# Conditional-weight selection moved from per-pair DRAM loads to an SBUF table read by the Scalar engine, with the first pair's tensor work reordered

A Trainium2 kernel in raw Bass, reviewed for correctness before it was run.

## The reference

~~~python
import numpy as np
import jax
import jax.numpy as jnp
def _softmax(x, axis=-1):
    return jax.nn.softmax(x, axis=axis)
def _gelu(x):
    return jax.nn.gelu(x, approximate=True)
def _silu(x):
    return jax.nn.silu(x)
def _sigmoid(x):
    return jax.nn.sigmoid(x)
def _layernorm(x, axis=-1, eps=1e-05):
    m = jnp.mean(x, axis=axis, keepdims=True)
    v = jnp.var(x, axis=axis, keepdims=True)
    return (x - m) / jnp.sqrt(v + eps)
def _scatter_add(tgt, idx, src, axis=0):
    return tgt.at[idx].add(src)
def _segment_sum(src, seg, n):
    return jax.ops.segment_sum(src, seg, n)
kernel_name = 'mk_adaln_ffn_d1_seqx_r4_237bf5'
def setup_inputs(seed: int=0):
    np.random.seed(seed)
    _w = jnp.asarray
    def _rec_inputs():
        import jax
        import jax.numpy as jnp
        _rk = jax.random.key(seed)
        x = -7.109e-05 + 0.9999 * jax.random.normal(jax.random.fold_in(_rk, 1), (128, 64, 1024), jnp.float32)
        _lenS = 64 - jax.random.randint(jax.random.fold_in(_rk, 7), (128,), 0, max(1, 64 // 4) + 1, jnp.int32)
        _lenS2 = 64 - jax.random.randint(jax.random.fold_in(_rk, 8), (128,), 0, max(1, 64 // 4) + 1, jnp.int32)
        itok_B_0_15 = jax.random.randint(jax.random.fold_in(_rk, 11), (128,), 0, 16, jnp.int32)
        return (x, itok_B_0_15)
    x, itok_B_0_15 = _rec_inputs()
    def _L0_cond_setup():
        import jax, jax.numpy as jnp
        import numpy as np
        B, C, T = (64, 64, 1024)
        S, D = (16, 64)
        key = jax.random.key(seed)
        k1, k2, k3 = jax.random.split(key, 3)
        x = jax.random.normal(k1, (B, C, T), dtype=jnp.float32)
        condition = jax.random.randint(k2, (B,), 0, S, dtype=jnp.int64)
        bound = float(np.sqrt(6.0 / C))
        weights = jax.random.uniform(k3, (S, C, D), dtype=jnp.float32, minval=-bound, maxval=bound)
        return {'x': x, 'condition': condition, 'weights': weights}
    _L0_cond_all = _L0_cond_setup()
    _L0_cond_in = {k: v for k, v in _L0_cond_all.items() if k in ('weights',)}
    del _L0_cond_all
    def _L0_ffn_setup():
        import jax, jax.numpy as jnp
        import numpy as np
        B, S, IN, OUT = (4, 512, 1024, 1024)
        key = jax.random.key(seed)
        k_x, k_w, k_s, k_b = jax.random.split(key, 4)
        x = jax.random.normal(k_x, (B, S, IN), dtype=jnp.float16)
        w_q = jax.random.randint(k_w, (IN, OUT), -128, 128, dtype=jnp.int32).astype(jnp.int8)
        scale = (jax.random.uniform(k_s, (OUT,), dtype=jnp.float32) * 0.02 + 0.001).astype(jnp.float16)
        bias = jax.random.normal(k_b, (OUT,), dtype=jnp.float16)
        return {'x': x, 'w_q': w_q, 'scale': scale, 'bias': bias}
    _L0_ffn_all = _L0_ffn_setup()
    _L0_ffn_in = {k: v for k, v in _L0_ffn_all.items() if k in ('w_q', 'scale', 'bias')}
    del _L0_ffn_all
    return {'x': x, 'itok_B_0_15': itok_B_0_15, 'L0_cond_weights': _L0_cond_in['weights'], 'L0_ffn_w_q': _L0_ffn_in['w_q'], 'L0_ffn_scale': _L0_ffn_in['scale'], 'L0_ffn_bias': _L0_ffn_in['bias']}
def reference(x, itok_B_0_15, L0_cond_weights, L0_ffn_w_q, L0_ffn_scale, L0_ffn_bias):
    import jax
    import jax.numpy as jnp
    def _L0_cond_ref(x, condition, weights):
        import jax, jax.numpy as jnp
        import numpy as np
        B, C, T = (64, 64, 1024)
        S, D = (16, 64)
        W = weights[condition]
        return jnp.einsum('bct,bcd->bdt', x, W)
    def _L0_ffn_ref(x, w_q, scale, bias):
        import jax, jax.numpy as jnp
        import numpy as np
        B, S, IN, OUT = (4, 512, 1024, 1024)
        w = w_q.astype(jnp.float16) * scale[None, :]
        out = jnp.einsum('bsi,io->bso', x, w)
        return out + bias
    x = x + _L0_ffn_ref(_L0_cond_ref(x, itok_B_0_15, L0_cond_weights), L0_ffn_w_q, L0_ffn_scale, L0_ffn_bias)
    return x
_drawn_inputs = setup_inputs
def setup_inputs(seed=0):
    import zlib
    import numpy as np
    out = dict(_drawn_inputs(seed))
    spreads = {}
    factors = {}
    for name, (base, spread) in spreads.items():
        noise = np.random.default_rng([zlib.crc32(name.encode()), seed]).standard_normal(out[name].shape)
        drawn = base * np.exp(spread * noise) if base else spread * noise
        out[name] = jnp.asarray(drawn.astype(out[name].dtype))
    for name, factor in factors.items():
        out[name] = (out[name] * factor).astype(out[name].dtype)
    return out
~~~

## The kernel before

This version passed the check below.

~~~python
import concourse.bass as bass
from concourse import mybir
from contextlib import ExitStack
def cond_ffn_residual(
    nc: bass.Bass,
    x: bass.AP,
    cond: bass.AP,
    cond_w: bass.AP,
    w_q_words: bass.AP,
    scale: bass.AP,
    bias: bass.AP,
    out: bass.AP,
):
    fp32 = mybir.dt.float32
    fp32r = mybir.dt.float32r
    fp16 = mybir.dt.float16
    int8 = mybir.dt.int8
    int32 = mybir.dt.int32
    ALU = mybir.AluOpType
    ACT = mybir.ActivationFunctionType
    P = 128
    B, C, T = x.shape
    S, _, D = cond_w.shape
    O = bias.shape[0]
    BP = P // C
    PAIRS = B // BP
    KT = T // P
    NH = 512
    HALVES = O // NH
    KQ = NH // P
    YB = KT // KQ
    SLOTS = 4
    ROUNDS = PAIRS // SLOTS
    WG = 2
    YS = 2
    DMA = 16
    x_pairs = x.rearrange("(n b) c t -> n (b c) t", b=BP)
    out_pairs = out.rearrange("(n b) d o -> n (b d) o", b=BP)
    wq_tiles = w_q_words.rearrange("(k p) o -> p k o", p=P)
    cond_w_rows = cond_w.rearrange("s c d -> (s c) d")
    ctx = ExitStack()
    with ctx:
        def sb(name, shape, dt):
            return ctx.enter_context(nc.sbuf_tensor(name, shape, dt))
        def pb(name, shape, dt):
            return ctx.enter_context(nc.psum_tensor(name, shape, dt))
        def sem(name):
            return ctx.enter_context(nc.semaphore(name))
        cond_sb = sb("cond_sb", [1, B], int32)
        wq_words = sb("wq_words", [P, KT, O // 4], int32)
        wq_sb = wq_words[:, :, :].bitcast(int8)
        wq16 = sb("wq16", [P, KT, O], fp16)
        w16 = sb("w16", [P, KT, O], fp16)
        w = sb("w", [P, KT, O], fp32r)
        scale_bc = sb("scale_bc", [P, O], fp16)
        bias_bc = sb("bias_bc", [P, O], fp16)
        xs = [sb(f"xs{s}", [P, T], fp32) for s in range(SLOTS)]
        cw = [sb(f"cw{s}", [P, BP * D], fp32) for s in range(SLOTS)]
        res = [sb(f"res{s}", [P, O], fp32) for s in range(SLOTS)]
        y_hi = [sb(f"y_hi{s}", [P, KT, P], fp32r) for s in range(YS)]
        y_lo = [sb(f"y_lo{s}", [P, KT, P], fp32r) for s in range(YS)]
        y_ps = [pb(f"y_ps{q}", [P, KQ, P], fp32) for q in range(YB)]
        z_ps = [[pb(f"z_ps{s}_{h}", [P, NH], fp32) for h in range(HALVES)] for s in range(YS)]
        s_cond = sem("cond_loaded")
        s_scale = sem("scale_loaded")
        s_bias = sem("bias_loaded")
        s_wq = [sem(f"wq_loaded{g}") for g in range(KT // WG)]
        s_wq16 = sem("wq16_ready")
        s_w16 = sem("w16_ready")
        s_w_even = sem("w_even_ready")
        s_w_odd = sem("w_odd_ready")
        s_x = [sem(f"x_loaded{s}") for s in range(SLOTS)]
        s_cw = [sem(f"cw_loaded{s}") for s in range(SLOTS)]
        s_zero = sem("cw_zeroed")
        s_y = sem("y_bank_done")
        s_yhi = sem("y_hi_ready")
        s_ylo = sem("y_lo_ready")
        s_z = sem("z_half_done")
        s_xb = sem("x_plus_bias_ready")
        s_res = sem("result_half_ready")
        s_tail = sem("last_pair_stored")
        s_out = [sem(f"out_stored{s}") for s in range(SLOTS)]
        block = ctx.enter_context(nc.Block())
        def rounds(eng, body):
            body(0, True, False)
            with eng.Fori(1, ROUNDS - 1) as r:
                body(r, False, False)
            body(ROUNDS - 1, False, True)
        @block.sync
        def _(sp):
            sp.dma_start(cond_sb[:, :], cond.rearrange("(a b) -> a b", a=1)).then_inc(s_cond, DMA)
            def load(pair, s):
                sp.dma_start(xs[s][:, :], x_pairs[bass.ds(pair, 1), :, :].rearrange("a p t -> (a p) t")
                             ).then_inc(s_x[s], DMA)
                for b in range(BP):
                    c = sp.value_load(cond_sb[0:1, bass.ds(pair * BP + b, 1)], min_val=0, max_val=S - 1)
                    sp.dma_start(cw[s][b * C:(b + 1) * C, b * D:(b + 1) * D],
                                 cond_w_rows[bass.ds(c * C, C), :]).then_inc(s_cw[s], DMA)
            sp.dma_start(xs[0][:, :], x_pairs[0, :, :]).then_inc(s_x[0], DMA)
            sp.wait_ge(s_cond, DMA)
            sp.wait_ge(s_zero, SLOTS)
            for b in range(BP):
                c = sp.value_load(cond_sb[0:1, b:b + 1], min_val=0, max_val=S - 1)
                sp.dma_start(cw[0][b * C:(b + 1) * C, b * D:(b + 1) * D],
                             cond_w_rows[bass.ds(c * C, C), :]).then_inc(s_cw[0], DMA)
            sp.wait_ge(s_wq[-1], DMA)
            for s in range(1, SLOTS):
                load(s, s)
            def body(r, first, last):
                for s in range(SLOTS):
                    pair = r * SLOTS + s
                    if not last:
                        sp.wait_ge(s_y, YB * (pair + 1))
                        sp.wait_ge(s_xb, pair + 1)
                        load(pair + SLOTS, s)
                    if last and s == SLOTS - 1:
                        for h in range(HALVES):
                            sp.wait_ge(s_res, HALVES * pair + h + 1)
                            o = slice(h * NH, (h + 1) * NH)
                            sp.dma_start(out_pairs[pair, :, o], res[s][:, o]).then_inc(s_tail, DMA)
                    else:
                        sp.wait_ge(s_res, HALVES * (pair + 1))
                        sp.dma_start(out_pairs[bass.ds(pair, 1), :, :].rearrange("a p o -> (a p) o"),
                                     res[s][:, :]).then_inc(s_out[s], DMA)
            rounds(sp, body)
            for s in range(SLOTS - 1):
                sp.wait_ge(s_out[s], DMA * ROUNDS)
            sp.wait_ge(s_out[SLOTS - 1], DMA * (ROUNDS - 1))
            sp.wait_ge(s_tail, DMA * HALVES)
        @block.gpsimd
        def _(pool):
            for k in range(1, KT, 2):
                pool.wait_ge(s_w16, k + 1)
                nc.gpsimd.tensor_copy(w[:, k, :], w16[:, k, :]).then_inc(s_w_odd, 1)
            pool.wait_ge(s_bias, DMA)
            def body(r, first, last):
                for s in range(SLOTS):
                    pair = r * SLOTS + s
                    pool.wait_ge(s_x[s], DMA * (r + 1))
                    if not first:
                        pool.wait_ge(s_out[s], DMA * r)
                    nc.gpsimd.tensor_tensor(res[s][:, :], xs[s][:, :], bias_bc[:, :], ALU.add
                                            ).then_inc(s_xb, 1)
            rounds(pool, body)
        @block.scalar
        def _(act):
            act.dma_start(scale_bc[:, :], scale.rearrange("(a o) -> a o", a=1).to_broadcast([P, O])
                          ).then_inc(s_scale, DMA)
            for g in range(KT // WG):
                act.dma_start(wq_words[:, g * WG:(g + 1) * WG, :], wq_tiles[:, g * WG:(g + 1) * WG, :]
                              ).then_inc(s_wq[g], DMA)
            act.dma_start(bias_bc[:, :], bias.rearrange("(a o) -> a o", a=1).to_broadcast([P, O])
                          ).then_inc(s_bias, DMA)
            for k in range(KT):
                act.wait_ge(s_wq[k // WG], DMA)
                nc.scalar.activation(wq16[:, k, :], wq_sb[:, k, :], ACT.Copy).then_inc(s_wq16, 1)
            def body(r, first, last):
                for s in range(SLOTS):
                    pair = r * SLOTS + s
                    if not first or s >= YS:
                        act.wait_ge(s_z, HALVES * (pair - YS + 1))
                    for q in range(YB):
                        act.wait_ge(s_y, YB * pair + q + 1)
                        nc.scalar.activation(y_hi[s % YS][:, q * KQ:(q + 1) * KQ, :], y_ps[q][:, :, :], ACT.Copy
                                             ).then_inc(s_yhi, 1)
            rounds(act, body)
        @block.vector
        def _(dve):
            for s in range(SLOTS):
                nc.vector.memset(cw[s][:, :], 0.0).then_inc(s_zero, 1)
            dve.wait_ge(s_scale, DMA)
            for k in range(KT):
                dve.wait_ge(s_wq16, k + 1)
                nc.vector.tensor_tensor(w16[:, k, :], wq16[:, k, :], scale_bc[:, :], ALU.mult
                                        ).then_inc(s_w16, 1)
                if k % 2 == 0:
                    dve.wait_ge(s_w16, k + 1)
                    nc.vector.tensor_copy(w[:, k, :], w16[:, k, :]).then_inc(s_w_even, 1)
            def split(pair, s, first):
                if not (first and s < YS):
                    dve.wait_ge(s_z, HALVES * (pair - YS + 1))
                for q in range(YB):
                    dve.wait_ge(s_yhi, YB * pair + q + 1)
                    ks = slice(q * KQ, (q + 1) * KQ)
                    nc.vector.tensor_tensor(y_lo[s % YS][:, ks, :], y_ps[q][:, :, :],
                                            y_hi[s % YS][:, ks, :].bitcast(fp32), ALU.subtract
                                            ).then_inc(s_ylo, 1)
            split(0, 0, True)
            def body(r, first, last):
                for s in range(SLOTS):
                    pair = r * SLOTS + s
                    if not (last and s == SLOTS - 1):
                        split(pair + 1, (s + 1) % SLOTS, first and s < SLOTS - 1)
                    dve.wait_ge(s_xb, pair + 1)
                    for h in range(HALVES):
                        dve.wait_ge(s_z, HALVES * pair + h + 1)
                        nc.vector.tensor_tensor(res[s][:, h * NH:(h + 1) * NH], z_ps[s % YS][h][:, :],
                                                res[s][:, h * NH:(h + 1) * NH], ALU.add
                                                ).then_inc(s_res, 1)
            rounds(dve, body)
        @block.tensor
        def _(pe):
            def stage1(pair, s, r, first):
                pe.wait_ge(s_x[s], DMA * (r + 1))
                pe.wait_ge(s_cw[s], BP * DMA * (r + 1))
                if not first:
                    pe.wait_ge(s_ylo, YB * pair)
                for q in range(YB):
                    for k in range(KQ):
                        t = (q * KQ + k) * P
                        last = nc.tensor.matmul(y_ps[q][:, k, :], xs[s][:, t:t + P], cw[s][:, :],
                                                start=True, stop=True)
                    last.then_inc(s_y, 1)
            def stage2(pair, s, first, first_pair):
                pe.wait_ge(s_yhi, YB * (pair + 1))
                pe.wait_ge(s_ylo, YB * (pair + 1))
                if not (first and s < YS):
                    pe.wait_ge(s_res, HALVES * (pair - YS + 1))
                def product(h, k):
                    for part in (y_hi, y_lo):
                        last = nc.tensor.matmul(z_ps[s % YS][h][:, :], part[s % YS][:, k, :],
                                                w[:, k, h * NH:(h + 1) * NH],
                                                start=(k == 0 and part is y_hi),
                                                stop=(k == KT - 1 and part is y_lo))
                    if k == KT - 1:
                        last.then_inc(s_z, 1)
                if first_pair:
                    for k in range(KT):
                        pe.wait_ge(s_w_odd if k % 2 else s_w_even, k // 2 + 1)
                        for h in range(HALVES):
                            product(h, k)
                else:
                    for h in range(HALVES):
                        for k in range(KT):
                            product(h, k)
            stage1(0, 0, 0, True)
            def body(r, first, last):
                for s in range(SLOTS):
                    pair = r * SLOTS + s
                    if not (last and s == SLOTS - 1):
                        stage1(pair + 1, (s + 1) % SLOTS, r + (s + 1) // SLOTS, False)
                    stage2(pair, s, first, first and s == 0)
            rounds(pe, body)
_INS = ['x', 'itok_B_0_15', 'L0_cond_weights', 'L0_ffn_w_q', 'L0_ffn_scale', 'L0_ffn_bias']
_OUTS = [((128, 64, 1024), 'float32')]
def kernel(**inputs):
    import numpy as _np
    import concourse.bacc as _bacc
    from concourse import mybir as _mybir
    from concourse.bass_utils import run_bass_kernel_spmd as _run
    nc = _bacc.Bacc("TRN2", target_bir_lowering=False, num_devices=1)
    arrays, args = {}, []
    for name in _INS:
        a = _np.ascontiguousarray(inputs[name])
        if a.dtype == _np.int8:
            a = a.view(_np.int32)
        arrays[f"in_{name}_dram"] = a
        args.append(nc.dram_tensor(f"in_{name}_dram", a.shape, _mybir.dt.from_np(a.dtype), kind="ExternalInput").ap())
    for i, (shape, dtype) in enumerate(_OUTS):
        dt = _mybir.dt.from_np(_np.dtype(dtype))
        args.append(nc.dram_tensor(f"out_{i}_dram", shape, dt, kind="ExternalOutput").ap())
    cond_ffn_residual(nc, *args)
    r = _run(nc, [arrays], core_ids=[0])
    got = tuple(r.results[0][f"out_{i}_dram"] for i in range(len(_OUTS)))
    return got[0]
~~~

## The change

All sixteen conditional matrices are loaded once into an SBUF table, duplicated over both 64-partition halves, with the host putting the channel axis first. The Scalar engine reads each sample's condition into a register and copies the chosen matrix from the table into the block-diagonal operand `cw`, which removes two small register-addressed DMAs per pair from the sync queue. The tensor engine also starts the first pair's second stage on the early weight tiles and places stage 1 of pair 1 halfway through it, so that matmuls need not wait for pair 1's load.

~~~diff
--- before.py
+++ after.py
@@ -19,9 +19,9 @@
     ALU = mybir.AluOpType
     ACT = mybir.ActivationFunctionType
     P = 128
     B, C, T = x.shape
-    S, _, D = cond_w.shape
+    _, S, D = cond_w.shape
     O = bias.shape[0]
     BP = P // C
     PAIRS = B // BP
     KT = T // P
@@ -36,9 +36,8 @@
     DMA = 16
     x_pairs = x.rearrange("(n b) c t -> n (b c) t", b=BP)
     out_pairs = out.rearrange("(n b) d o -> n (b d) o", b=BP)
     wq_tiles = w_q_words.rearrange("(k p) o -> p k o", p=P)
-    cond_w_rows = cond_w.rearrange("s c d -> (s c) d")
     ctx = ExitStack()
     with ctx:
         def sb(name, shape, dt):
             return ctx.enter_context(nc.sbuf_tensor(name, shape, dt))
@@ -46,8 +45,9 @@
             return ctx.enter_context(nc.psum_tensor(name, shape, dt))
         def sem(name):
             return ctx.enter_context(nc.semaphore(name))
         cond_sb = sb("cond_sb", [1, B], int32)
+        table = sb("table", [P, S, D], fp32)
         wq_words = sb("wq_words", [P, KT, O // 4], int32)
         wq_sb = wq_words[:, :, :].bitcast(int8)
         wq16 = sb("wq16", [P, KT, O], fp16)
         w16 = sb("w16", [P, KT, O], fp16)
@@ -61,17 +61,18 @@
         y_lo = [sb(f"y_lo{s}", [P, KT, P], fp32r) for s in range(YS)]
         y_ps = [pb(f"y_ps{q}", [P, KQ, P], fp32) for q in range(YB)]
         z_ps = [[pb(f"z_ps{s}_{h}", [P, NH], fp32) for h in range(HALVES)] for s in range(YS)]
         s_cond = sem("cond_loaded")
+        s_table = sem("table_loaded")
         s_scale = sem("scale_loaded")
         s_bias = sem("bias_loaded")
         s_wq = [sem(f"wq_loaded{g}") for g in range(KT // WG)]
         s_wq16 = sem("wq16_ready")
         s_w16 = sem("w16_ready")
         s_w_even = sem("w_even_ready")
         s_w_odd = sem("w_odd_ready")
         s_x = [sem(f"x_loaded{s}") for s in range(SLOTS)]
-        s_cw = [sem(f"cw_loaded{s}") for s in range(SLOTS)]
+        s_cw = sem("cw_ready")
         s_zero = sem("cw_zeroed")
         s_y = sem("y_bank_done")
         s_yhi = sem("y_hi_ready")
         s_ylo = sem("y_lo_ready")
@@ -88,22 +89,14 @@
             body(ROUNDS - 1, False, True)
         @block.sync
         def _(sp):
             sp.dma_start(cond_sb[:, :], cond.rearrange("(a b) -> a b", a=1)).then_inc(s_cond, DMA)
+            for b in range(BP):
+                sp.dma_start(table[b * C:(b + 1) * C, :, :], cond_w).then_inc(s_table, DMA)
             def load(pair, s):
                 sp.dma_start(xs[s][:, :], x_pairs[bass.ds(pair, 1), :, :].rearrange("a p t -> (a p) t")
                              ).then_inc(s_x[s], DMA)
-                for b in range(BP):
-                    c = sp.value_load(cond_sb[0:1, bass.ds(pair * BP + b, 1)], min_val=0, max_val=S - 1)
-                    sp.dma_start(cw[s][b * C:(b + 1) * C, b * D:(b + 1) * D],
-                                 cond_w_rows[bass.ds(c * C, C), :]).then_inc(s_cw[s], DMA)
-            sp.dma_start(xs[0][:, :], x_pairs[0, :, :]).then_inc(s_x[0], DMA)
-            sp.wait_ge(s_cond, DMA)
-            sp.wait_ge(s_zero, SLOTS)
-            for b in range(BP):
-                c = sp.value_load(cond_sb[0:1, b:b + 1], min_val=0, max_val=S - 1)
-                sp.dma_start(cw[0][b * C:(b + 1) * C, b * D:(b + 1) * D],
-                             cond_w_rows[bass.ds(c * C, C), :]).then_inc(s_cw[0], DMA)
+            load(0, 0)
             sp.wait_ge(s_wq[-1], DMA)
             for s in range(1, SLOTS):
                 load(s, s)
             def body(r, first, last):
@@ -150,8 +143,20 @@
                 act.dma_start(wq_words[:, g * WG:(g + 1) * WG, :], wq_tiles[:, g * WG:(g + 1) * WG, :]
                               ).then_inc(s_wq[g], DMA)
             act.dma_start(bias_bc[:, :], bias.rearrange("(a o) -> a o", a=1).to_broadcast([P, O])
                           ).then_inc(s_bias, DMA)
+            def select(pair, s):
+                for b in range(BP):
+                    c = act.value_load(cond_sb[0:1, bass.ds(pair * BP + b, 1)], min_val=0, max_val=S - 1)
+                    rows = slice(b * C, (b + 1) * C)
+                    nc.scalar.activation(cw[s][rows, b * D:(b + 1) * D],
+                                          table[rows, bass.ds(c, 1), :].rearrange("p a d -> p (a d)"), ACT.Copy
+                                          ).then_inc(s_cw, 1)
+            act.wait_ge(s_cond, DMA)
+            act.wait_ge(s_table, BP * DMA)
+            act.wait_ge(s_zero, SLOTS)
+            for s in range(SLOTS):
+                select(s, s)
             for k in range(KT):
                 act.wait_ge(s_wq[k // WG], DMA)
                 nc.scalar.activation(wq16[:, k, :], wq_sb[:, k, :], ACT.Copy).then_inc(s_wq16, 1)
             def body(r, first, last):
@@ -162,8 +167,10 @@
                     for q in range(YB):
                         act.wait_ge(s_y, YB * pair + q + 1)
                         nc.scalar.activation(y_hi[s % YS][:, q * KQ:(q + 1) * KQ, :], y_ps[q][:, :, :], ACT.Copy
                                              ).then_inc(s_yhi, 1)
+                    if not last:
+                        select(pair + SLOTS, s)
             rounds(act, body)
         @block.vector
         def _(dve):
             for s in range(SLOTS):
@@ -201,9 +208,9 @@
         @block.tensor
         def _(pe):
             def stage1(pair, s, r, first):
                 pe.wait_ge(s_x[s], DMA * (r + 1))
-                pe.wait_ge(s_cw[s], BP * DMA * (r + 1))
+                pe.wait_ge(s_cw, BP * (pair + 1))
                 if not first:
                     pe.wait_ge(s_ylo, YB * pair)
                 for q in range(YB):
                     for k in range(KQ):
@@ -225,8 +232,10 @@
                     if k == KT - 1:
                         last.then_inc(s_z, 1)
                 if first_pair:
                     for k in range(KT):
+                        if k == KT // 2:
+                            stage1(1, 1, 0, False)
                         pe.wait_ge(s_w_odd if k % 2 else s_w_even, k // 2 + 1)
                         for h in range(HALVES):
                             product(h, k)
                 else:
@@ -236,9 +245,9 @@
             stage1(0, 0, 0, True)
             def body(r, first, last):
                 for s in range(SLOTS):
                     pair = r * SLOTS + s
-                    if not (last and s == SLOTS - 1):
+                    if not (first and s == 0) and not (last and s == SLOTS - 1):
                         stage1(pair + 1, (s + 1) % SLOTS, r + (s + 1) // SLOTS, False)
                     stage2(pair, s, first, first and s == 0)
             rounds(pe, body)
 _INS = ['x', 'itok_B_0_15', 'L0_cond_weights', 'L0_ffn_w_q', 'L0_ffn_scale', 'L0_ffn_bias']
@@ -253,8 +262,10 @@
     for name in _INS:
         a = _np.ascontiguousarray(inputs[name])
         if a.dtype == _np.int8:
             a = a.view(_np.int32)
+        if name == 'L0_cond_weights':
+            a = _np.ascontiguousarray(a.transpose(1, 0, 2))
         arrays[f"in_{name}_dram"] = a
         args.append(nc.dram_tensor(f"in_{name}_dram", a.shape, _mybir.dt.from_np(a.dtype), kind="ExternalInput").ap())
     for i, (shape, dtype) in enumerate(_OUTS):
         dt = _mybir.dt.from_np(_np.dtype(dtype))
~~~

## The check

The check is the build for the chip, then a run in the instruction-level simulator with its race detector on. The run must end, and the outputs must be finite and agree with the reference within bounds. The ways it can end:

A. it passes
B. a data race: two accesses to the same memory (SBUF, PSUM or DRAM) that nothing orders, a PSUM bank conflict among them
C. a semaphore race: a wait that different increments can meet, or an increment or clear that is not ordered with a wait and can change what the wait sees
D. deadlock or hang: instructions wait on each other for ever, whether the build finds the cycle, the simulator stops, or the run times out
E. NaN or inf turns up in an output or on the way
F. wrong values: finite, but they differ from the reference by more than the check allows
G. a read of memory that was never written or still holds another tile's data, or an access out of bounds
H. the build refuses the kernel: no space, an operand or instruction that the hardware rules do not allow, or a check of the builder such as low-precision accumulation
I. the chip stops the program with an error

## The review, before the run

Constants: BP = 2, PAIRS = 64, KT = 8, YB = 2, HALVES = 2, SLOTS = 4, ROUNDS = 16.

**`cw[s]`, the buffer whose writer changed.** DVE zeroes it, ACT writes the two diagonal blocks and PE reads it.
- Zero before copy: `act.wait_ge(s_zero, SLOTS)` precedes every `select`. The off-diagonal zeros reach PE through the same chain, since `s_cw` rises only after that wait.
- Copy before read: `pe.wait_ge(s_cw, BP * (pair + 1))`. ACT alone increments `s_cw`, twice per pair and in ascending pair order: pairs 0 to 3 up front, then `pair + SLOTS` after each pair. The total is 8 + 15·8 = 128, and the last wait is 2·64 = 128.
- Reuse: `select(pair + SLOTS, s)` follows ACT's wait for `s_y >= YB * pair + 2`. That count comes from the last matmul of stage 1 for `pair`, the final reader of that slot. The same chain orders the new write after the older ACT write.

**`table` and `cond_sb`.** Two DMAs fill the two halves of `table` and share `s_table`. The only wait is for 32, the full total, so no partial count can pass it. `cond_sb` is covered by `act.wait_ge(s_cond, DMA)`. Neither buffer is written again.

**Indices and layout.** The host transpose gives (64, 16, 64), and `_, S, D = cond_w.shape` gives S = 16 and D = 64. Thus `table[b*64 + c, s, d]` holds `weights[s, c, d]`, which is what the block rows and columns need. The largest `cond_sb` index comes from pair 63: 63·2 + 1 = 127. In the loop r reaches 14, so `pair + SLOTS` reaches 63, and the last round skips `select`. Input and output of the copy share start partition 0 or 64.

**PE order in pair 0.** `stage1(1, 1, 0, False)` now runs at k == 4 inside `stage2`, and the body skips it through `not (first and s == 0)`, so it runs exactly once.
- It waits for `s_x[1] >= 16`, `s_cw >= 4` and `s_ylo >= 2`. The last protects both `y_ps` banks: DVE's subtract is the last reader and itself follows ACT's copy.
- The two open accumulation groups are in `z_ps[0][0]` and `z_ps[0][1]`. Stage 1's start flags clear only the `y_ps` banks. The Trainium skill's PSUM page limits that clear to the output's own 2 KiB bank, so partial sums survive.

**Deadlock.** DVE finishes its weight work and `split(0)` before `split(1)`, which needs ACT's pair 1 copy and so PE's stage 1. PE reaches that stage after two even and two odd weight tiles. Neither depends on `split(1)`: DVE's even tiles come earlier, and Pool's odd tiles need only `s_w16`. ACT's opening selects need DVE memsets and SP DMAs, which wait on nothing. From then on a select runs about four pairs ahead of its use.

**Sync queue.** `load` now moves only x, still behind `s_y` and `s_xb`. Dropping SP's condition and zero waits is right, because SP no longer touches `cw`. No use of `cond_w_rows` or `s_cw[s]` remains.

**Space.** SBUF use is about 140 KiB per partition, including 4 KiB for the table. PSUM stays at six banks.

**Numerics.** The copy is fp32 to fp32, so stage 1 sees the same operands as before. Every byte of `table` and `cw` is written before it is read.

**Least trusted.** The input `table[rows, bass.ds(c, 1), :].rearrange("p a d -> p (a d)")` is a register-offset operand of an ACT instruction, with the register loaded by `act.value_load` inside a `Fori`. The old code used the same load and a dynamic slice on SP, but only for DMAs. The PSUM page reports ACT Copy run with a register-held offset, though on its output. Only the input is dynamic here, the static steps are plain, and c is bounded to 0..15. The 24 loads on ACT match the 24 SP had before, so register pressure should hold.

Chances: A 89%, B 2%, C 2%, D 1%, E 0.5%, F 1.5%, G 1%, H 2.5%, I 0.5%.

Forecast: A.

## The result

The version passed the check.

## An earlier try

An earlier version of this change failed with a data race:

~~~text
RaceCondition: Serialization hazard (Pool instruction with Q7 core 0 reading SBUF partitions 64-79 then Pool instruction with Q7 core 4 reading SBUF partitions 64-79): the earlier instruction is Pool instruction #12 and engine Pool is only synchronized with Pool instructions through #4 when the current instruction issues; two Q7 cores both reading, or both writing, the same 16 SBUF partitions at the same time can corrupt data and hang the Pool engine (seen on trn2 hardware). Make the Pool engine wait for the earlier instruction's completion before it issues the current one.
Earlier instruction:
I-310 :  PL TensorCopy out=[dt.float32@cw3_set+8256:[[128, 64], [1, 64]]] in=[dt.float32@table_set:R[Pool_tmp_317][[1024, 64], [1, 64]]]  update:S[cw_ready]++1
Current instruction:
I-320 :  PL TensorCopy wait:S[w16_ready]>=2 out=[dt.float32r@w_set+1024:[[8192, 128], [1, 1024]]] in=[dt.float16@w16_set+1024:[[8192, 128], [1, 1024]]]  update:S[w_odd_ready]++1
~~~

From that version to this one:

~~~diff
--- before.py
+++ after.py
@@ -122,18 +122,6 @@
             sp.wait_ge(s_tail, DMA * HALVES)
         @block.gpsimd
         def _(pool):
-            def select(pair, s):
-                for b in range(BP):
-                    c = pool.value_load(cond_sb[0:1, bass.ds(pair * BP + b, 1)], min_val=0, max_val=S - 1)
-                    rows = slice(b * C, (b + 1) * C)
-                    nc.gpsimd.tensor_copy(cw[s][rows, b * D:(b + 1) * D],
-                                          table[rows, bass.ds(c, 1), :].rearrange("p a d -> p (a d)")
-                                          ).then_inc(s_cw, 1)
-            pool.wait_ge(s_cond, DMA)
-            pool.wait_ge(s_table, BP * DMA)
-            pool.wait_ge(s_zero, SLOTS)
-            for s in range(SLOTS):
-                select(s, s)
             for k in range(1, KT, 2):
                 pool.wait_ge(s_w16, k + 1)
                 nc.gpsimd.tensor_copy(w[:, k, :], w16[:, k, :]).then_inc(s_w_odd, 1)
@@ -146,9 +134,6 @@
                         pool.wait_ge(s_out[s], DMA * r)
                     nc.gpsimd.tensor_tensor(res[s][:, :], xs[s][:, :], bias_bc[:, :], ALU.add
                                             ).then_inc(s_xb, 1)
-                    if not last:
-                        pool.wait_ge(s_y, YB * (pair + 1))
-                        select(pair + SLOTS, s)
             rounds(pool, body)
         @block.scalar
         def _(act):
@@ -159,6 +144,18 @@
                               ).then_inc(s_wq[g], DMA)
             act.dma_start(bias_bc[:, :], bias.rearrange("(a o) -> a o", a=1).to_broadcast([P, O])
                           ).then_inc(s_bias, DMA)
+            def select(pair, s):
+                for b in range(BP):
+                    c = act.value_load(cond_sb[0:1, bass.ds(pair * BP + b, 1)], min_val=0, max_val=S - 1)
+                    rows = slice(b * C, (b + 1) * C)
+                    nc.scalar.activation(cw[s][rows, b * D:(b + 1) * D],
+                                          table[rows, bass.ds(c, 1), :].rearrange("p a d -> p (a d)"), ACT.Copy
+                                          ).then_inc(s_cw, 1)
+            act.wait_ge(s_cond, DMA)
+            act.wait_ge(s_table, BP * DMA)
+            act.wait_ge(s_zero, SLOTS)
+            for s in range(SLOTS):
+                select(s, s)
             for k in range(KT):
                 act.wait_ge(s_wq[k // WG], DMA)
                 nc.scalar.activation(wq16[:, k, :], wq_sb[:, k, :], ACT.Copy).then_inc(s_wq16, 1)
@@ -171,6 +168,8 @@
                         act.wait_ge(s_y, YB * pair + q + 1)
                         nc.scalar.activation(y_hi[s % YS][:, q * KQ:(q + 1) * KQ, :], y_ps[q][:, :, :], ACT.Copy
                                              ).then_inc(s_yhi, 1)
+                    if not last:
+                        select(pair + SLOTS, s)
             rounds(act, body)
         @block.vector
         def _(dve):
~~~

## Why

**The earlier try and the engine.** The earlier version ran the same `select` on Pool, and its run stopped there. The output `cw3_set+8256` is row 64, column 64 of a 128-wide tile, since 64·128 + 64 = 8256. That makes the earlier instruction the opening `select` for s = 3, b = 1, on partitions 64 to 127. The current instruction writes `w_set+1024`, which is the k = 1 weight copy over all 128 partitions.

The two share no bytes that matter: one reads `table`, the other `w16`. The message objects to something else. Core 0 served partitions 64-79 in the first and core 4 serves them in the second, and both read them unordered. The only wait between the two, `pool.wait_ge(s_w16, k + 1)`, is met by DVE, and DVE's weight work waits for nothing from Pool.

This version moves `select` to ACT, and the diff between the versions touches nothing else. The instructions left on Pool, `tensor_copy(w[:, k, :], ...)` and `tensor_tensor(res[s][:, :], ...)`, all start at partition 0 and cover 128 partitions, so a core meets the same partitions in each. Keeping `select` on Pool with a wait on its own completion, as the message advises, was not run.

**Reuse of `cw[s]`.** The Pool version had an explicit `pool.wait_ge(s_y, YB * (pair + 1))` before `select`. On ACT that line is gone, because the q = 1 trip of `act.wait_ge(s_y, YB * pair + q + 1)` is the same wait: 2·pair + 2. The increment it waits for sits on the last matmul of stage 1 for `pair`, the last reader of the slot. `select(pair + SLOTS, s)` comes after that loop. Placed at the top of the trip, it could have overwritten `cw[s]` while PE still read it (not run).

**One counter for all slots.** `s_cw` is raised only by ACT, twice per pair, in pair order. It reaches 8 before the loop, then 8 + 15·8 = 128. The last PE wait, `BP * (pair + 1)`, is 2·64 = 128. A single in-order producer is what lets one counter replace four. `s_table` is shared by two DMAs, but the one wait asks for the whole 32.

**Stage 1 inside pair 0.** `stage1(1, 1, 0, False)` runs at k = 4, and `not (first and s == 0)` keeps the body from running it again. Without that guard `s_y` would run two ahead for the rest of the kernel, and ACT and SP waits would pass early (not run). Its wait `s_ylo >= 2` is already met at the head of `stage2`, so both `y_ps` banks have been read. The open groups lie in `z_ps[0][0]` and `z_ps[0][1]`, other tensors of a full bank each, so the new start flags do not touch them.

No cycle arises. In DVE's stream all even weight tiles and `split(0)` come before `split(1)`. `split(1)` waits for ACT's pair 1 copy, which waits for PE's stage 1 at k = 4. Of the weight tiles PE waits only for k = 0 to 3 on the way there. Its other waits there (`s_x`, `s_cw`, and `s_yhi` and `s_ylo` for pair 0) and the remaining tiles do not depend on `split(1)`.

**Layout.** The host's `a.transpose(1, 0, 2)` puts the channel on axis 0, so `table[b*64 + c, s, d]` is `weights[s, c, d]`. The comparison with the reference passed, so the register-selected matrices were right for the drawn conditions.

**Not settled.** The earlier try had the same PE order and stopped on the Pool hazard, so it says nothing for or against that order; only the final pass does. No timing is shown, so whether the change is faster is open.

## On a chip

The pass leaves open how the chip handles the ACT read of `table` at a register-held offset. The Trainium skill's SBUF page says a start address held in a register is not checked by the back end; from the code, each offset is a multiple of 64 fp32 elements, so alignment holds. Whether fp32r products on the chip match the simulator's closely enough rests on nothing shown.

## The review in hindsight

The forecast was right. The step that decided it was the chain for `cw[s]`: ACT's existing wait on `s_y` before `select(pair + SLOTS, s)`, together with the count of 128 against 128 on `s_cw`. The checks on the moved stage 1, its single execution and its banks, also hold, and the place given least trust, the register-offset operand on ACT, was accepted by build and simulator.

Two points went unstated, and this version did not need them: `select` does not run on Pool here, and the Pool block is unchanged from the kernel that passed before. The review notes that "Input and output of the copy share start partition 0 or 64" but does not ask what a start at 64 means for the engine that runs the copy. On Pool one of these copies raised the hazard, because for a start at 64 the cores are dealt different partitions than in the 128-partition instruction that follows, with no completion wait between the two. The review also does not say that the instructions still on Pool all cover the same partitions.

The space figure, "about 140 KiB per partition", is somewhat high: the tiles add to about 130.5 KiB. Either is far below the limit.

## What to carry to other kernels

When work on part of the partitions is placed on Pool beside work on all 128, compare which core serves which partitions in every two Pool instructions that no completion wait separates, adjacent or not. Two cores both reading, or both writing, the same 16 partitions need a completion wait or an explicit drain between them, even when the tensors differ. When work moves to another engine, list the waits it had and find the line on the new engine that now stands for each; a wait already there for other data may serve; check that it is on the same semaphore, at a count at least as high, and that it comes before the moved work.
